# A change to a kernel

A Trainium2 kernel in raw Bass for eight cores. Each change is traced through the code before it is run; then its result is given, and at the end why.

## The inputs

From the reference program:

~~~python
kernel_name = 'mk_decoder_preln_d1_seqx_r8_8889a7'
~~~

The reference program's inputs, by name, type and shape, before any split over the cores:

~~~text
x: float32 [8, 256, 256]
ctx_2048: float32 [8, 1601, 256]
L0_attn_Wq: float32 [256, 2048]
L0_attn_Wk: float32 [256, 512]
L0_attn_Wv: float32 [256, 512]
L0_attn_Wo: float32 [2048, 256]
L0_xattn_q_w: float32 [256, 256]
L0_xattn_q_b: float32 [256]
L0_xattn_k_w: float32 [256, 256]
L0_xattn_k_b: float32 [256]
L0_xattn_v_w: float32 [256, 256]
L0_xattn_v_b: float32 [256]
L0_xattn_k_img_w: float32 [256, 256]
L0_xattn_k_img_b: float32 [256]
L0_xattn_v_img_w: float32 [256, 256]
L0_xattn_v_img_b: float32 [256]
L0_xattn_o_w: float32 [256, 256]
L0_xattn_o_b: float32 [256]
L0_xattn_norm_q_w: float32 [256]
L0_xattn_norm_k_w: float32 [256]
L0_xattn_norm_k_img_w: float32 [256]
L0_ffn_Wr: float32 [256, 8]
L0_ffn_Wg: float32 [8, 256, 256]
L0_ffn_Wu: float32 [8, 256, 256]
L0_ffn_Wd: float32 [8, 256, 256]
~~~

## The kernel

This version passes the check below. Parts that the changes do not touch are left out, as marked.

~~~python
import concourse.bass as bass
from concourse import mybir
from contextlib import ExitStack
F32 = mybir.dt.float32
BF16 = mybir.dt.bfloat16
F32R = mybir.dt.float32r
I32 = mybir.dt.int32
ALU = mybir.AluOpType
ACT = mybir.ActivationFunctionType
X_AXIS = mybir.AxisListType.X
P = 128
CORES, S, D = 8, 256, 256
NT = S // P
FT = D // P
LN_EPS, RMS_EPS = 1e-5, 1e-6
HQ, HKV, HD, WIN = 16, 4, 128, 64
NBLK = S // WIN
NSTEP = NBLK * 2
P_RING = 4
NH, XD = 16, 16
N_TXT, N_IMG = 1344, 257
NKEY = N_TXT + N_IMG
KT_TILES = -(-NKEY // P)
LAST = NKEY - (KT_TILES - 1) * P
MIX = N_TXT // P
HALF = N_TXT - MIX * P
NG = 4
HH = NH // 2
PHASES = [(0, 0), (1, 0), (0, 1), (1, 1)]
NPH = len(PHASES)
XSTEP = NPH * KT_TILES
PARTS = [(0, 0), (1, 0), (2, 0), (0, 1), (1, 1), (0, 2), (1, 2)]
QSLOT = [(0, 3), (3, 5), (5, 7)]
NPART = len(PARTS)
KROWS = XD * NPART
XROWS = KROWS + 2
MAXN = N_TXT // 3
MAX_CHUNKS = [(0, MAXN), (MAXN, MAXN), (2 * MAXN, MAXN), (N_TXT, N_IMG)]
NCHK = len(MAX_CHUNKS)
NO_SCORE = -3e38
XP_RING = 3
KW_RING = 3
CHUNKS = [(0, 2), (2, 4), (4, 6), (6, 8), (8, 10), (10, 11), (11, 13)]
NCH = len(CHUNKS)
NORM_BATCHES = [(0, 6), (6, 13)]
VW = XD + 1
E, F = 8, 256
W_RING = 4
W_RAW = 2
NEWTON = 3
def kinds_of(t):
    return [(0, 0, P)] if t < MIX else [(0, 0, HALF), (1, HALF, P)] if t == MIX else [(1, 0, key_count(t))]
def chunk_of(t):
    return next((j, t - t0) for j, (t0, t1) in enumerate(CHUNKS) if t0 <= t < t1)
def v_slots(t):
    return (t,) if t < MIX else (MIX, MIX + 1) if t == MIX else (t + 1,)
def key_count(t):
    return LAST if t == KT_TILES - 1 else P
def chunk_keys(j):
    return CHUNKS[j][0] * P, min(CHUNKS[j][1] * P, NKEY)
def key_kinds(j):
    k0, k1 = chunk_keys(j)
    return [(w, max(k0, a), min(k1, b)) for w, a, b in ((0, 0, N_TXT), (1, N_TXT, NKEY)) if max(k0, a) < min(k1, b)]
COPIED = [(0, 2, 3, 5, 6), (3,), (3,), (3,)]
COPIES = [(ph, h) for ph in range(NPH) for h in COPIED[ph]]
def maxima(ph):
    out, behind = [], []
    for h in range(HH):
        units = [("mx", ph, h, c) for c in range(NCHK)]
        out += units[:2] + behind + units[2:]
        behind = [("hm", ph, h)] if h in COPIED[ph] else []
    return out + behind
FRONT = [(("ak", 0), 0), (("ak", 1), 1), (("aq", 0), 1), (("aq", 1), 1), (("ak", 2), 1), (("ak", 3), 2), (("vt", 0), 1), (("vt", 1), 0),
         (("aq", 2), 1), (("aq", 3), 2), (("aq", 4), 1), (("kind",), 0), (("aq", 5), 1), (("aq", 6), 0), (("aq", 7), 0)]
class Context:
    def __init__(self):
        self.made, self.squared = 0, 0
        self.after = [(6, g) for g in ([("kr", 0)], [], [("sc", 0)], [("kt", 0), ("sc", 1), ("ks", 0)],
                                       [("kp", 0), ("kt", 1), ("sc", 2), ("ks", 1)], [("kp", 1), ("kt", 2), ("ks", 2)])]
        self.after += [(13, g) for g in ([("kr", 1), ("kp", 2)], [], [("sc", 3)], [("kt", 3), ("sc", 4)],
                                         [("ks", 3), ("kt", 4), ("sc", 5)], [("ks", 4), ("kt", 5), ("kp", 3), ("sc", 6)],
                                         [("ks", 5), ("kt", 6), ("kp", 4)], [("ks", 6), ("kp", 5)],
                                         [("kp", 6), ("krow",)] + [("kd", g) for g in range(NG)])]
    def product(self):
        t = self.made
        self.made += 1
        j, i = chunk_of(t)
        last = t + 1 == CHUNKS[j][1]
        return [("kv", t)] + self.squares(t) + ([("ct", j + 2)] if last and j + 2 < NCH else [])
    def squares(self, until):
        out = [("sq", t) for t in range(self.squared, until)]
        self.squared = until
        return out
    def next(self):
        if not self.after or self.after[0][0] > self.made:
            return []
        need, group = self.after.pop(0)
        return (self.squares(need) if self.squared < need else []) + group
def schedule():
    context = Context()
    ev = [("ln",), ("ct", 0)] + context.product() + [("xt",), ("ct", 1)]
# ... lines 102 to 106 left out
    def some(n):
        return [early.pop(0) for _ in range(min(n, len(early)))]
    behind = {3: [("o", 0, 0), ("o", 0, 1)], 4: [("o", 0, 2), ("o", 0, 3), ("x1", 0)], 5: [("xa", 0), ("xT", 0)], 6: [("q", 0), ("qsq", 0)],
              7: [("qr", 0)]}
    for i in range(-2, NSTEP):
# ... lines 112 to 114 left out
        ev += [("e", i + 1)] if 0 <= i + 1 < NSTEP else []
        ev += [("t", i)] if i >= 0 else []
        ev += [("v", i - 1)] if i >= 1 and i != 4 else []
        ev += context.next() + behind.get(i, [])
    while context.after:
        ev += context.next()
    ev += [("o", 1, 0), ("o", 1, 1), ("v", NSTEP - 1), ("qx", 0, 0), ("qx", 0, 1)]
    ev += [("o", 1, 2), ("qx", 0, 2), ("qx", 0, 3)] + some(8) + [("o", 1, 3)] + some(4) + [("x1", 1)]
    ev += some(5) + [("xa", 1)] + some(2) + [("xT", 1)] + some(2) + [("q", 1), ("qsq", 1)]
    ev += some(len(early)) + [("mred", 0), ("mpost", 0), ("qr", 1), ("wd", 0), ("wd", 1), ("wrd",), ("xb", 0), ("xb", 1)]
    mid = {s: [] for s in range(XSTEP)}
    end = {s: [] for s in range(XSTEP + 1)}
    for ph in range(1, NPH):
        s0, s1 = max(0, KT_TILES * (ph - 1) - 3), KT_TILES * ph - 3
        units = maxima(ph)
        for i, e in enumerate(units):
            at, part = divmod(i * (s1 - s0) * 3 // len(units), 3)
            (mid if part == 0 else end)[s0 + at].append(e)
        end[s1 - 1] += [("mred", ph)]
        end[s1] += [("mpost", ph)]
    for at, steps in ((2, [("qx", 1, 0), ("qx", 1, 1)]), (4, [("qx", 1, 2), ("qx", 1, 3)])):
        end[at] += steps
    for ph in range(NPH - 1):
        mid[KT_TILES * (ph + 1) + 2] += [("otr", ph)]
    for at, steps in ((30, [("atr", 0)]), (32, [("oproj", 0)]), (33, [("ln3", 0)]), (35, [("cT", 0)])):
        end[at] += steps
    for e, at in ((0, 14), (1, 24), (2, 32), (3, 40)):
        end[at] += [("ws", e), ("wd", e + W_RAW)]
    end[45] += [("wr",)]
    for s in range(XSTEP):
        ev += [("st", s)] + mid[s]
        if s:
            ev += [("pv", s - 1)]
        if s and s % KT_TILES == 0:
            ev += [("oev", s // KT_TILES - 1)]
        ev += end[s]
    ev += [("pv", XSTEP - 1), ("oev", NPH - 1), ("otr", NPH - 1), ("atr", 1), ("oproj", 1), ("ln3", 1), ("cT", 1)]
    for e in range(E + 1):
        if e < E:
            ev += [("gu", e)]
        if e == 0:
            ev += [("router",)]
        if e:
            ev += [("dn", e - 1)]
        if e < E:
            ev += [("hi", e)] + ([("gates",)] if e == 0 else [])
        if e and e - 1 + W_RING < E:
            ev += [("ws", e - 1 + W_RING)]
            if e - 1 + W_RING + W_RAW < E:
                ev += [("wd", e - 1 + W_RING + W_RAW)]
    return ev
SCHEDULE = schedule()
MISC1 = dict.fromkeys(("ct", "kv", "kt", "xT", "q", "qx", "mx", "mpost"), (6, 7))
MISC3 = dict.fromkeys(("mx", "mpost", "xT", "q", "qx", "otr", "atr", "oproj", "cT"), (4, 5, 7))
BANKS = [MISC1 | dict.fromkeys(("xt", "ak", "aq", "vt", "v"), (4, 5)) | {"s": (0, 1), "t": (2, 3)},
         MISC1 | {"v": (4,), "o": (5,), "s": (0, 1), "t": (2, 3), "mx": (0, 1, 2, 3)},
         MISC3 | {"st": (0, 2), "gu": (0, 2), "router": (7,), "dn": (4, 5)}]
O_BANK = 6
def bank_uses():
    used, turn, place, stretch, before = [0] * 8, {}, {}, 0, None
    for e in SCHEDULE:
        if e[0] == ("o", "st")[min(stretch, 1)] and stretch < 2:
            stretch, turn = stretch + 1, {}
            before = list(used)
        e = e[:2] if e[0] == "o" else e
        banks = BANKS[stretch].get(e[0])
        if banks and e not in place:
            k = turn.get(banks, 0)
            turn[banks] = k + 1
# ... lines 184 to 187 left out
PLACE, USED_BEFORE = bank_uses()
def decoder_layer(nc, a, out):
    ctx = ExitStack()
    with ctx:
        def sb(name, shape, dt=F32, stack=ctx):
            return stack.enter_context(nc.sbuf_tensor(name, shape, dt))
        def sem(name):
            return ctx.enter_context(nc.semaphore(name))
        X = sb("X", [P, NT, D])
        ident = sb("ident", [P, P])
        identb = sb("identb", [P, P], BF16)
        stats = sb("stats", [P, NT, 6])
        meanvar = sb("meanvar", [P, NT, 2])
        rstd = sb("rstd", [P, NT])
        newton_v = sb("newton_v", [P, KT_TILES])
        newton_h = sb("newton_h", [P, KT_TILES])
        newton_t = sb("newton_t", [P, KT_TILES])
        newton_y = sb("newton_y", [P, KT_TILES], I32)
        pool_newton = [sb(f"pool_newton_{n}", [P, KT_TILES]) for n in "vt"]
        minus_half = sb("minus_half", [P, KT_TILES])
        xo_w = sb("xo_w", [P, FT, D])
        xo_b = sb("xo_b", [P, D])
        Vc = sb("Vc", [P, KT_TILES + 1, NH, VW])
        ks01_made = sb("ks01_made", [P, 4 * NKEY])
        ks23_wq = sb("ks23_wq", [P, 4 * NKEY])
        KS = [m[:, :].bitcast(BF16).rearrange("p (g h n) -> p g h n", g=2, h=4) for m in (ks01_made, ks23_wq)]
        QS = sb("QS", [P, NG, 4, S], BF16)
        xq_w = sb("xq_w", [P, FT, D])
        xq_b = sb("xq_b", [P, D])
        norm_q = sb("norm_q", [P, D])
        xn = sb("xn", [P, NT, D])
        qraw = sb("qraw", [P, NT, D])
        qres = xn
        qparts = sb("qparts", [P, NT, NH, NPART, XD], BF16)
        sumsq_q = sb("sumsq_q", [P, NT])
        q_rstd = sb("q_rstd", [P, NT])
        xmax = sb("xmax", [P, NPH, HH, NCHK])
        mtop = sb("mtop", [P, 2, HH])
        mneg = sb("mneg", [P, 2 * HH])
        mT = sb("mT", [2 * HH, P], BF16)
        junk = sb("junk", [P, D])
        with ExitStack() as sa:
            XT = sb("XT", [P, FT, S], stack=sa)
            xT = XT
            made = ks01_made
            at = [k * FT * 2 * D for k in range(6)]
            xkv_w = [made[:, at[i]:at[i + 1]].rearrange("p (f n) -> p f n", f=FT) for i in range(2)]
            ctxT = made[:, at[2]:at[3]].rearrange("p (r f n) -> p r f n", r=2, f=FT)
            xkv_b = [made[:, at[3] + 2 * D * i:at[3] + 2 * D * (i + 1)] for i in range(2)]
            wk = made[:, at[4]:at[5]].rearrange("p (f n) -> p f n", f=FT)
            XN = made[:, at[5]:at[5] + NT * D].rearrange("p (t n) -> p t n", t=NT)
            maskf = made[:, at[5] + NT * D:at[5] + NT * D + 3 * P].rearrange("p (m n) -> p m n", m=3)
# ... lines 240 to 243 left out
            VT = wv_vt[:, FT * HKV * HD:].rearrange("p (h n) -> p h n", h=HKV)
            kw = wv_vt[:, 0:KW_RING * FT * 2 * P].rearrange("p (r f n) -> p r f n", r=KW_RING, f=FT)
            wo = sb("wo", [P, HQ, D], stack=sa)
            QT = sb("QT", [P, NBLK, HQ, WIN], stack=sa)
            KT = sb("KT", [P, HKV, S], stack=sa)
            V = sb("V", [P, 3, HKV * HD], stack=sa)
            PA = sb("PA", [P, P_RING, 512], stack=sa)
            PT = sb("PT", [P, 2, 512], stack=sa)
            OT = sb("OT", [P, HQ, S], stack=sa)
# ... lines 253 to 257 left out
            norm_k = sb("norm_k", [P, 2, FT], stack=sa)
            ctxk = sb("ctxk", [P, KT_TILES, D], stack=sa)
            kindf = OT[0:2, :, :].rearrange("p h n -> p (h n)")[:, 0:NKEY]
            kind = qparts[0:2, :, :, :, :].rearrange("p u h i d -> p (u h i d)")[:, 0:NKEY]
            sumsq = sb("sumsq", [P, KT_TILES], stack=sa)
            k_rstd = sb("k_rstd", [P, KT_TILES], stack=sa)
        with ExitStack() as sc:
            attnT = sb("attnT", [P, FT, S], stack=sc)
            XN3 = sb("XN3", [P, NT, D], stack=sc)
            XT3 = sb("XT3", [P, 2, FT, S], F32R, stack=sc)
            silu = sb("silu", [P, 2, FT * S], stack=sc)
            hf = sb("hf", [P, 2, FT * S], stack=sc)
            hT = sb("hT", [P, 2, 2, FT, S], F32R, stack=sc)
            PX = sb("PX", [P, XP_RING, 2, 512], stack=sc)
            Osb = sb("Osb", [P, 2, S], stack=sc)
            copied = sb("copied", [P, 2, NCHK - 1, MAXN], BF16, stack=sc)
            attn = sb("attn", [P, NT, D], stack=sc)
            oinv = sb("oinv", [P, 2, 2, 4], stack=sc)
            otmp = sb("otmp", [P, 2, 2, 64], stack=sc)
            wr = sb("wr", [P, FT, E], stack=sc)
            wrp = sb("wrp", [P, 2, FT, E], F32R, stack=sc)
            tri = sb("tri", [P, E, E], stack=sc)
            w3 = sb("w3", [P, W_RAW, 3, FT, F], stack=sc)
            w3p = sb("w3p", [P, W_RING, 2, 3, FT, F], F32R, stack=sc)
            logit = sb("logit", [P, NT, E], stack=sc)
            prob = sb("prob", [P, NT, E], stack=sc)
            beats = sb("beats", [P, NT, E, E], stack=sc)
            ties = sb("ties", [P, NT, E, E], stack=sc)
            rank = sb("rank", [P, NT, E], stack=sc)
            gate = sb("gate", [P, NT, E], stack=sc)
            top = sb("top", [P, NT], stack=sc)
            topsum = sb("topsum", [P, NT], stack=sc)
        psum = ctx.enter_context(nc.psum_tensor("psum", [P, 8, 512], F32))
        bank = [psum[:, b, :] for b in range(8)]
        bank_full = [sem(f"bank_full{b}") for b in range(8)]
        bank_free = [sem(f"bank_free{b}") for b in range(8)]
        chain, pool_chain = sem("chain"), sem("pool_chain")
        load_x, load_ident, load_mask = sem("load_x"), sem("load_ident"), sem("load_mask")
        load_k, load_v, load_o = sem("load_k"), sem("load_v"), sem("load_o")
        load_q = [sem(f"load_q{q}") for q in range(4)]
        load_kind, load_norm, load_xq, load_xo = sem("load_kind"), sem("load_norm"), sem("load_xq"), sem("load_xo")
        load_xkv = [sem("load_xkv_txt"), sem("load_xkv_img")]
        ctx_loaded = [sem(f"ctx_loaded{i}") for i in range(4)]
        const_ready = sem("const_ready")
        sums_cleared = sem("sums_cleared")
        v_init = sem("v_init")
        kind_cast, kind_rows = sem("kind_cast"), sem("kind_rows")
        xn_ready = sem("xn_ready")
        a_negmax, a_norm = sem("a_negmax"), sem("a_norm")
        sq_done, k_root, k_scaled = sem("sq_done"), sem("k_root"), sem("k_scaled")
        k_first, k_second, k_split = sem("k_first"), sem("k_second"), sem("k_split")
        ks_loaded = [sem(f"ks_loaded{g}") for g in range(NG)]
        b_xn, x_biased = sem("b_xn"), sem("x_biased")
        b_stats, b_root, q_root = sem("b_stats"), sem("b_root"), sem("q_root")
        qsq_done, q_parts, q_copied = sem("qsq_done"), sem("q_parts"), sem("q_copied")
        copied_part, copied_max = sem("copied_part"), sem("copied_max")
        mneg_ready, m_rows = sem("mneg_ready"), sem("m_rows")
        pv_done, o_evac, attn_part = sem("pv_done"), sem("o_evac"), sem("attn_part")
        load_w = [sem(f"load_w{i}") for i in range(W_RAW)]
        load_r, wr_split = sem("load_r"), sem("wr_split")
        w_hi, w_lo = sem("w_hi"), sem("w_lo")
        c_xn, c_xhi, c_shift, c_exp = sem("c_xn"), sem("c_xhi"), sem("c_shift"), sem("c_exp")
        c_silu, c_hhi, c_hlo = sem("c_silu"), sem("c_hhi"), sem("c_hlo")
        stored = sem("stored")
        block = ctx.enter_context(nc.Block())
        def wait_full(eng, *e):
            b, n = PLACE[e]
            eng.wait_ge(bank_full[b], n + 1)
        def wait_read(eng, *e):
            b, n = PLACE[e]
            eng.wait_ge(bank_free[b], n + 1)
        def wait_all_read(eng, steps):
            last = {}
            for e in steps:
                b, n = PLACE[e]
                last[b] = max(last.get(b, 0), n + 1)
            for b, n in sorted(last.items()):
                eng.wait_ge(bank_free[b], n)
        def link_on(eng, semaphore):
            count = [0]
            def link(ins):
                count[0] += 1
                ins.then_inc(semaphore, 1)
                eng.wait_ge(semaphore, count[0])
            return link
        @block.sync
        def _(sp):
            def load_heads(w, n, h0, h1, done):
                sp.dma_start(w[:, :, h0 * HD:h1 * HD],
                             a[n][:, h0 * HD:h1 * HD].rearrange("(f p) n -> p f n", p=P)).then_inc(done, 16)
            def wt(name):
                return a[name].rearrange("(f p) n -> p f n", p=P)
            c_ = a["ctx"]
            def load_text(t0, t1, done):
                sp.dma_start(ctxk[:, t0:t1, :], c_[N_IMG + t0 * P:N_IMG + t1 * P, :].rearrange("(t p) d -> p t d", p=P)).then_inc(done, 16)
# ... lines 353 to 355 left out
            def load_kv(i, s):
                sp.dma_start(xkv_w[i][:, :, 0:D], wt(f"wT_k{s}")).then_inc(load_xkv[i], 16)
                sp.dma_start(xkv_w[i][:, :, D:2 * D], wt(f"wT_v{s}")).then_inc(load_xkv[i], 16)
                sp.dma_start(xkv_b[i][:, 0:D], a[f"L0_xattn_k{s}_b"].partition_broadcast(P)).then_inc(load_xkv[i], 16)
                sp.dma_start(xkv_b[i][:, D:2 * D], a[f"L0_xattn_v{s}_b"].partition_broadcast(P)).then_inc(load_xkv[i], 16)
# ... lines 361 to 366 left out
            load_kv(1, "_img")
            sp.dma_start(ctxk[0:HALF, MIX, :], c_[N_IMG + MIX * P:NKEY, :]).then_inc(ctx_loaded[3], 16)
            sp.dma_start(ctxk[HALF:P, MIX, :], c_[0:P - HALF, :]).then_inc(ctx_loaded[3], 16)
            sp.dma_start(ctxk[:, MIX + 1, :], c_[P - HALF:2 * P - HALF, :]).then_inc(ctx_loaded[3], 16)
# ... lines 371 to 386 left out
            for e in SCHEDULE:
                kind_, arg = e[0], e[1:]
                if kind_ == "krow":
                    sp.wait_ge(kind_cast, 1)
                    wait_all_read(sp, [("kv", t) for t in range(KT_TILES)])
                    wait_all_read(sp, [("ak", k) for k in range(2)])
                    sp.wait_ge(k_split, NCH)
                    for half in range(2):
                        sp.dma_start(KS[half][KROWS:XROWS, :, :, :].rearrange("p g h n -> p (g h) n"),
                                     kind.unsqueeze(1).to_broadcast([2, NH // 2, NKEY])).then_inc(kind_rows, 16)
                elif kind_ == "kd":
                    g = arg[0]
# ... lines 399 to 409 left out
                elif kind_ == "wd":
# ... lines 411 to 415 left out
                    if ex >= W_RAW:
                        sp.wait_ge(w_lo, ex - W_RAW + 1)
                    for j, n in enumerate(("L0_ffn_Wg", "L0_ffn_Wu", "L0_ffn_Wd")):
                        sp.dma_start(w3[:, ex % W_RAW, j, :, :], a[n][ex].rearrange("(f p) n -> p f n", p=P)).then_inc(load_w[ex % W_RAW], 16)
            wait_read(sp, "dn", E - 1)
            sp.dma_start(out.rearrange("(t p) d -> p t d", p=P), X[:, :, :]).then_inc(stored, 16)
            sp.wait_ge(stored, 16)
        @block.tensor
        def _(pe):
            def product(dst, stationary, moving, first, last):
                for k, (s_, m_) in enumerate(((0, 0), (0, 1), (1, 0))):
                    mm = pe.matmul(dst, stationary(s_), moving(m_), start=first and k == 0, stop=last and k == 2)
                return mm
            def project(dst, w, head):
                for f in range(FT):
                    mm = pe.matmul(dst, w[:, f, head * HD:(head + 1) * HD], XT[:, f, :], start=(f == 0), stop=(f == FT - 1))
                return mm
            pe.wait_ge(load_ident, 16)
            OBv = bank[O_BANK].rearrange("p (k q) -> p k q", k=2)
            for e in SCHEDULE:
# ... lines 436 to 448 left out
                elif kind_ == "ak":
                    k = arg[0]
                    if k == 0:
                        wait_read(pe, "xt")
                    pe.wait_ge(load_k if k < 2 else load_v, 16)
                    for u in range(2):
                        mm = project(dst[:, u * S:(u + 1) * S], wk if k < 2 else wv, 2 * (k % 2) + u)
# ... lines 456 to 513 left out
                elif kind_ == "ct":
                    j = arg[0]
                    pe.wait_ge(ctx_loaded[(0, 1, 2, 2, 2, 3, 3)[j]], 64 if j >= 5 else 16)
                    for f in range(FT):
                        for i, t in enumerate(range(*CHUNKS[j])):
# ... lines 519 to 591 left out
                elif kind_ == "pv":
# ... lines 593 to 596 left out
                    if s == 0:
                        pe.wait_ge(bank_free[O_BANK], USED_BEFORE[O_BANK])
                        wait_all_read(pe, [("kv", k) for k in range(KT_TILES)])
                    if t == 0 and ph:
                        pe.wait_ge(o_evac, ph)
                    wait_read(pe, "st", s)
                    for v in v_slots(t):
                        for h in range(HH):
# ... lines 605 to 623 left out
                elif kind_ == "oproj":
                    u = arg[0]
                    pe.wait_ge(load_xo, 32)
                    wait_read(pe, "atr", u)
                    for f in range(FT):
                        mm = pe.matmul(dst[:, 0:D], attnT[:, f, u * P:(u + 1) * P], xo_w[:, f, :], start=(f == 0), stop=(f == FT - 1))
                    mm.then_inc(done, 1)
                elif kind_ == "cT":
                    u = arg[0]
                    pe.wait_ge(c_xn, u + 1)
                    for f in range(FT):
                        mm = pe.transpose(dst[:, f * P:(f + 1) * P], XN3[:, u, f * P:(f + 1) * P], ident[:, :])
                    mm.then_inc(done, 1)
                elif kind_ == "router":
                    pe.wait_ge(wr_split, 2)
                    for t in range(NT):
                        for f in range(FT):
                            mm = product(dst[:, t * E:(t + 1) * E], lambda p: XT3[:, p, f, t * P:(t + 1) * P],
                                         lambda p: wrp[:, p, f, :], f == 0, f == FT - 1)
                    mm.then_inc(done, 1)
                elif kind_ == "gu":
                    ex = arg[0]
                    if ex == 0:
                        wait_all_read(pe, [("cT", u) for u in range(NT)])
                    pe.wait_ge(w_lo, ex + 1)
                    for j in range(2):
                        for m in range(FT):
                            for f in range(FT):
                                mm = product(bank[b + j][:, m * S:(m + 1) * S], lambda p: w3p[:, ex % W_RING, p, j, f, m * P:(m + 1) * P],
                                             lambda p: XT3[:, p, f, :], f == 0, f == FT - 1)
                    mm.then_inc(done, 1)
                elif kind_ == "dn":
                    ex = arg[0]
                    pe.wait_ge(c_hlo, ex + 1)
                    for t in range(NT):
                        for m in range(FT):
                            mm = product(dst[:, t * D:(t + 1) * D], lambda p: hT[:, ex % 2, p, m, t * P:(t + 1) * P],
                                         lambda p: w3p[:, ex % W_RING, p, 2, m, :], m == 0, m == FT - 1)
                    mm.then_inc(done, 1)
        @block.scalar
        def _(act):
            act.wait_ge(sums_cleared, 2)
            for e in SCHEDULE:
                kind_, arg = e[0], e[1:]
                if e in PLACE:
                    b, n = PLACE[e]
                    src, done = bank[b], bank_free[b]
                    src_f = src.rearrange("p (f n) -> p f n", f=FT)
                if kind_ == "xt":
                    wait_full(act, *e)
                    act.activation(XT[:, :, :], src_f, ACT.Copy).then_inc(done, 1)
                elif kind_ == "kind":
                    act.wait_ge(load_kind, 16)
                    act.activation(kind, kindf, ACT.Copy).then_inc(kind_cast, 1)
                elif kind_ == "aq":
                    k = arg[0]
                    wait_full(act, *e)
                    act.activation(QT[:, :, 2 * k:2 * k + 2, :].rearrange("p b h q -> p h b q"),
                                   src.rearrange("p (h b q) -> p h b q", h=2, b=NBLK), ACT.Copy).then_inc(done, 1)
                elif kind_ == "e":
                    i = arg[0]
                    b, n = PLACE["s", i]
                    src, done = bank[b], bank_free[b]
                    act.wait_ge(a_negmax, i + 1)
                    if i >= P_RING:
                        wait_full(act, "t", i - P_RING)
                    for q in range(4):
                        ins = act.activation(PA[:, i % P_RING, q * P:(q + 1) * P], src[:, q * P:(q + 1) * P], ACT.Exp,
                                             bias=negmax[:, i % P_RING, q:q + 1], scale=1.0 / HD,
                                             accum_out=rowsum[:, i % P_RING, q:q + 1])
                    ins.then_inc(done, 1)
                elif kind_ == "t":
                    i = arg[0]
                    wait_full(act, *e)
                    if i >= 2:
                        wait_full(act, "v", i - 2)
                    act.activation(PT[:, i % 2, :], src, ACT.Copy).then_inc(done, 1)
                elif kind_ == "ct":
                    k0, k1 = chunk_keys(arg[0])
                    wait_full(act, *e)
                    act.activation(ctxT[:, arg[0] % 2, :, 0:k1 - k0], src_f[:, :, 0:k1 - k0], ACT.Copy).then_inc(done, 1)
                elif kind_ == "sq":
                    t = arg[0]
# ... lines 707 to 711 left out
                elif kind_ == "kt":
# ... lines 713 to 717 left out
                    for w, s0, s1 in key_kinds(j):
                        for f in range(FT):
                            part = src_f[:, f, s0 - k0:s1 - k0]
                            ins = act.activation(kp[:, 0, f, s0:s1], part, ACT.Copy, scale=norm_k[:, w, f:f + 1])
                    ins.then_inc(k_first, 1)
                elif kind_ == "kp":
                    j = arg[0]
                    k0, k1 = chunk_keys(j)
                    wait_read(act, "kt", j)
                    act.activation(kp[:, 1, :, k0:k1], kw[:, j % KW_RING, :, 0:k1 - k0], ACT.Copy).then_inc(k_second, 1)
                elif kind_ == "xT":
                    u = arg[0]
                    wait_full(act, *e)
                    act.activation(xT[:, :, u * P:(u + 1) * P], src[:, 0:D].rearrange("p (f n) -> p f n", f=FT), ACT.Copy).then_inc(done, 1)
                elif kind_ == "qsq":
                    u = arg[0]
                    wait_read(act, "q", u)
                    if u == 0:
                        act.wait_ge(sq_done, KT_TILES)
                    else:
                        act.wait_ge(qsq_done, u)
                    act.activation(junk[:, :], qraw[:, u, :], ACT.Square, accum_out=sumsq_q[:, u:u + 1]).then_inc(qsq_done, 1)
                elif kind_ == "qr":
                    u = arg[0]
                    for i, (s0, s1) in enumerate(QSLOT):
                        act.wait_ge(q_parts, 3 * u + i + 1)
                        act.activation(qparts[:, u, :, s0 + 1:s1, :],
                                       qparts[:, u, :, s0:s0 + 1, :].to_broadcast([P, NH, s1 - s0 - 1, XD]), ACT.Copy).then_inc(q_copied, 1)
                elif kind_ == "qx":
                    u, g = arg
                    wait_full(act, *e)
                    act.activation(QS[0:KROWS, g, :, u * P:(u + 1) * P], src[0:KROWS, :].rearrange("p (h n) -> p h n", h=4),
                                   ACT.Copy).then_inc(done, 1)
                elif kind_ == "mx" and arg[:2] in COPIES and arg[2] < NCHK - 1:
                    i = COPIES.index(arg[:2])
                    wait_full(act, *e)
                    if i >= 2:
                        act.wait_ge(copied_max, i - 1)
                    act.activation(copied[:, i % 2, arg[2], :], src[:, 0:MAXN], ACT.Copy).then_inc(done, 1)
                elif kind_ == "st":
                    s = arg[0]
                    kn = key_count(s % KT_TILES)
                    wait_full(act, *e)
                    if s >= XP_RING:
                        act.wait_ge(pv_done, s - XP_RING + 1)
                    act.activation(PX[0:kn, s % XP_RING, :, :], psum[0:kn, b:b + 2, :], ACT.Exp, scale=float(XD) ** -0.5).then_inc(done, 1)
                elif kind_ == "oev":
                    g = arg[0]
                    act.wait_ge(pv_done, KT_TILES * (g + 1))
                    if g:
                        wait_full(act, "otr", g - 1)
                    act.activation(Osb[:, :, :], bank[O_BANK].rearrange("p (k q) -> p k q", k=2), ACT.Copy).then_inc(o_evac, 1)
                elif kind_ == "atr":
                    wait_full(act, *e)
                    act.activation(attnT[:, :, arg[0] * P:(arg[0] + 1) * P], src[:, 0:D].rearrange("p (f n) -> p f n", f=FT), ACT.Copy).then_inc(done, 1)
                elif kind_ == "wr":
                    act.wait_ge(load_r, 32)
                    act.activation(wrp[:, 0, :, :], wr[:, :, :], ACT.Copy).then_inc(wr_split, 1)
                elif kind_ == "ws" and arg[0] >= W_RING:
                    ex = arg[0]
                    act.wait_ge(load_w[ex % W_RAW], 48 * (ex // W_RAW + 1))
                    wait_full(act, "dn", ex - W_RING)
                    act.activation(w3p[:, ex % W_RING, 0, :, :, :], w3[:, ex % W_RAW, :, :, :], ACT.Copy).then_inc(w_hi, 1)
                elif kind_ == "cT":
                    wait_full(act, *e)
                    act.activation(XT3[:, 0, :, arg[0] * P:(arg[0] + 1) * P], src[:, 0:D].rearrange("p (f n) -> p f n", f=FT), ACT.Copy).then_inc(c_xhi, 1)
                elif kind_ == "router":
                    act.wait_ge(c_shift, 1)
                    act.activation(prob[:, :, :], logit[:, :, :], ACT.Exp).then_inc(c_exp, 1)
                elif kind_ == "gu":
                    ex = arg[0]
                    wait_full(act, *e)
                    act.activation(silu[:, ex % 2, :], bank[b], ACT.Silu).then_inc(c_silu, 1)
                elif kind_ == "hi":
                    ex = arg[0]
                    wait_read(act, "gu", ex)
                    if ex >= 2:
                        wait_full(act, "dn", ex - 2)
                    act.activation(hT[:, ex % 2, 0, :, :], hf[:, ex % 2, :].rearrange("p (m n) -> p m n", m=FT), ACT.Copy).then_inc(c_hhi, 1)
        @block.vector
        def _(dve):
# ... lines 799 to 816 left out
            def layer_norm(tiles, dst):
                t0, t1 = tiles[0], tiles[-1] + 1
                for t in tiles:
                    ins = dve.bn_stats(stats[:, t, :], X[:, t, :])
                link(ins)
                for t in tiles:
                    ins = dve.bn_aggr(meanvar[:, t, :], stats[:, t, :])
                link(ins)
                inverse_root(meanvar[:, t0:t1, 1], 1.0, LN_EPS, len(tiles), rstd[:, t0:t1])
                for t in tiles:
                    ins = dve.tensor_scalar(dst[:, t, :], X[:, t, :], meanvar[:, t, 0:1], rstd[:, t:t + 1], ALU.subtract, ALU.mult)
                return ins
# ... lines 829 to 831 left out
            for e in SCHEDULE:
# ... lines 833 to 855 left out
                elif kind_ == "n":
# ... lines 857 to 859 left out
                    pv = PA[:, r, :].rearrange("p (q k) -> p q k", q=4)
                    dve.tensor_tensor(pv, pv, rowinv[:, r, :].unsqueeze(2).to_broadcast([P, 4, P]), ALU.mult).then_inc(a_norm, 1)
                elif kind_ == "v":
                    blk, j = divmod(arg[0], 2)
# ... lines 864 to 873 left out
                elif kind_ == "kv":
# ... lines 875 to 880 left out
                    for v, (i, r0, r1) in zip(v_slots(t), kinds_of(t)):
                        dve.tensor_tensor(ctxk[r0:r1, t, :], src[r0:r1, 0:D], xkv_b[i][r0:r1, 0:D], ALU.add)
                        ins = dve.tensor_tensor(Vc[r0:r1, v, :, 0:XD], src[r0:r1, D:2 * D].rearrange("p (h d) -> p h d", d=XD),
                                                xkv_b[i][r0:r1, D:2 * D].rearrange("p (h d) -> p h d", d=XD), ALU.add)
                    ins.then_inc(done, 1)
                elif kind_ == "sc":
                    t0, t1 = CHUNKS[arg[0]]
                    dve.wait_ge(k_root, 1 + next(i for i, (_, until) in enumerate(NORM_BATCHES) if t1 <= until))
                    for t in range(t0, t1):
                        kn = key_count(t)
                        ins = dve.tensor_scalar(ctxk[0:kn, t, :], ctxk[0:kn, t, :], k_rstd[0:kn, t:t + 1], None, ALU.mult)
                    ins.then_inc(k_scaled, 1)
                elif kind_ == "ks":
                    j = arg[0]
# ... lines 895 to 901 left out
                    for w, s0, s1 in key_kinds(j):
                        for f in range(FT):
                            ins = dve.scalar_tensor_tensor(out=kw[:, j % KW_RING, f, s0 - k0:s1 - k0], in0=src_f[:, f, s0 - k0:s1 - k0],
                                                           scalar=norm_k[:, w, f:f + 1], in1=kp[:, 0, f, s0:s1], op0=ALU.mult, op1=ALU.subtract)
                    ins.then_inc(done, 1)
                elif kind_ == "x1":
                    u = arg[0]
# ... lines 909 to 911 left out
                elif kind_ == "xa":
                    u = arg[0]
                    dve.wait_ge(b_root, u + 1)
                    dve.tensor_scalar(xn[:, u, :], X[:, u, :], meanvar[:, u, 0:1], rstd[:, u:u + 1], ALU.subtract, ALU.mult).then_inc(b_xn, 1)
                elif kind_ == "q":
                    u = arg[0]
                    wait_full(dve, *e)
                    dve.tensor_tensor(qraw[:, u, :], src[:, 0:D], xq_b[:, :], ALU.add).then_inc(done, 1)
                elif kind_ == "qr":
# ... lines 921 to 933 left out
                    dve.wait_ge(q_parts, 3 * u + 2)
                    dve.tensor_tensor(part[2], res, part[1], ALU.subtract).then_inc(q_parts, 1)
                elif kind_ == "mx":
                    ph, h, c = arg
# ... lines 938 to 959 left out
                elif kind_ == "otr":
# ... lines 961 to 964 left out
                    for kd in range(2):
                        ins = dve.tensor_tensor(otmp[:, kd, :, :].rearrange("p g (h d) -> p g h d", h=4), ov[:, kd, :, :, 0:XD],
                                                oinv[:, kd, :, :].unsqueeze(3).to_broadcast([P, 2, 4, XD]), ALU.mult)
                    ins.then_inc(done, 1)
                    wait_read(dve, *e)
                    dve.tensor_tensor(attn[:, qt, P * half:P * (half + 1)], otmp[:, 0, :, :].rearrange("p g n -> p (g n)"),
# ... lines 971 to 976 left out
                elif kind_ == "ln3":
                    wait_read(dve, "oproj", arg[0])
                    layer_norm([arg[0]], XN3).then_inc(c_xn, 1)
                elif kind_ == "cT":
                    u = arg[0]
                    dve.wait_ge(c_xhi, u + 1)
                    dve.tensor_tensor(XT3[:, 1, :, u * P:(u + 1) * P], src[:, 0:D].rearrange("p (f n) -> p f n", f=FT),
                                      XT3[:, 0, :, u * P:(u + 1) * P].bitcast(F32), ALU.subtract).then_inc(done, 1)
                elif kind_ == "router":
                    wait_full(dve, *e)
                    lv = src[:, 0:NT * E].rearrange("p (t e) -> p t e", e=E)
                    link(dve.tensor_reduce(top[:, :], lv, X_AXIS, ALU.max))
                    dve.tensor_tensor(logit[:, :, :], lv, top[:, :].unsqueeze(2).to_broadcast([P, NT, E]), ALU.subtract).then_inc(c_shift, 1)
                elif kind_ == "gates":
                    dve.wait_ge(c_exp, 1)
# ... lines 992 to 1004 left out
                elif kind_ == "gu":
                    ex = arg[0]
                    dve.wait_ge(c_silu, ex + 1)
                    if ex >= 2:
                        dve.wait_ge(c_hlo, ex - 1)
                    dve.tensor_tensor(hf[:, ex % 2, :], silu[:, ex % 2, :], bank[b + 1], ALU.mult).then_inc(done, 1)
                elif kind_ == "hi":
                    ex = arg[0]
                    dve.wait_ge(c_hhi, ex + 1)
                    dve.tensor_tensor(hT[:, ex % 2, 1, :, :], hf[:, ex % 2, :].rearrange("p (m n) -> p m n", m=FT),
                                      hT[:, ex % 2, 0, :, :].bitcast(F32), ALU.subtract).then_inc(c_hlo, 1)
                elif kind_ == "dn":
                    ex = arg[0]
                    wait_full(dve, *e)
                    if ex:
                        wait_read(dve, "dn", ex - 1)
                    for t in range(NT):
                        ins = dve.scalar_tensor_tensor(out=X[:, t, :], in0=src[:, t * D:(t + 1) * D], scalar=gate[:, t, ex:ex + 1],
                                                       in1=X[:, t, :], op0=ALU.mult, op1=ALU.add)
                    ins.then_inc(done, 1)
        @block.gpsimd
        def _(pool):
            link = link_on(pool, pool_chain)
            def inverse_root(src, scale, eps, y):
                n = y.shape[1]
                v, t = (k[:, 0:n] for k in pool_newton)
                link(pool.tensor_scalar(v, src, scale, eps, ALU.mult, ALU.add))
                link(pool.tensor_tensor(y, v, minus_half[:, 0:n], ALU.pow))
                link(pool.tensor_tensor(t, y, y, ALU.mult))
                link(pool.tensor_tensor(t, t, v, ALU.mult))
                link(pool.tensor_scalar(t, t, -0.5, 1.5, ALU.mult, ALU.add))
                return pool.tensor_tensor(y, y, t, ALU.mult)
            link(pool.memset(minus_half[:, :], -0.5))
            pool.memset(Vc[:, :, :, :], 1.0).then_inc(v_init, 1)
            pool.wait_ge(v_init, 1)
            pool.memset(Vc[HALF:P, MIX, :, :], 0.0).then_inc(v_init, 1)
            pool.wait_ge(v_init, 2)
            pool.memset(Vc[0:HALF, MIX + 1, :, :], 0.0).then_inc(v_init, 1)
            pool.wait_ge(load_ident, 16)
            pool.wait_ge(load_mask, 16)
            pool.tensor_copy(identb[:, :], ident[:, :])
            for m in range(4):
                ins = pool.tensor_copy(mask[:, :, m, :], maskf[:, :, :])
            ins.then_inc(const_ready, 1)
            for e in SCHEDULE:
                kind_, arg = e[0], e[1:]
                if kind_ == "kr":
                    t0, t1 = NORM_BATCHES[arg[0]]
                    pool.wait_ge(sq_done, t1)
                    inverse_root(sumsq[:, t0:t1], 1.0 / D, RMS_EPS, k_rstd[:, t0:t1]).then_inc(k_root, 1)
                elif kind_ == "x1":
                    u = arg[0]
                    pool.wait_ge(b_stats, u + 1)
                    inverse_root(meanvar[:, u, 1:2], 1.0, LN_EPS, rstd[:, u:u + 1]).then_inc(b_root, 1)
                elif kind_ == "qsq":
                    u = arg[0]
                    pool.wait_ge(qsq_done, u + 1)
                    inverse_root(sumsq_q[:, u:u + 1], 1.0 / D, RMS_EPS, q_rstd[:, u:u + 1]).then_inc(q_root, 1)
                elif kind_ == "kp":
                    j = arg[0]
                    k0, k1 = chunk_keys(j)
                    pool.wait_ge(k_second, j + 1)
                    pool.tensor_tensor(kp[:, 2, :, k0:k1], kw[:, j % KW_RING, :, 0:k1 - k0], kp[:, 1, :, k0:k1], ALU.subtract).then_inc(k_split, 1)
                elif kind_ == "xb":
                    u = arg[0]
                    pool.wait_ge(b_xn, u + 1)
                    pool.wait_ge(load_xo, 32)
                    pool.tensor_tensor(X[:, u, :], X[:, u, :], xo_b[:, :], ALU.add).then_inc(x_biased, 1)
                elif kind_ == "wr":
                    pool.wait_ge(wr_split, 1)
                    pool.tensor_tensor(wrp[:, 1, :, :], wr[:, :, :], wrp[:, 0, :, :].bitcast(F32), ALU.subtract).then_inc(wr_split, 1)
                elif kind_ == "ws":
                    ex = arg[0]
                    if ex < W_RING:
                        pool.wait_ge(load_w[ex % W_RAW], 48 * (ex // W_RAW + 1))
                        pool.tensor_copy(w3p[:, ex % W_RING, 0, :, :, :], w3[:, ex % W_RAW, :, :, :]).then_inc(w_hi, 1)
                    pool.wait_ge(w_hi, ex + 1)
                    pool.tensor_tensor(w3p[:, ex % W_RING, 1, :, :, :], w3[:, ex % W_RAW, :, :, :],
                                       w3p[:, ex % W_RING, 0, :, :, :].bitcast(F32), ALU.subtract).then_inc(w_lo, 1)
def kernel(**inputs):
    import numpy as _np
    import concourse.bacc as _bacc
    from concourse.bass_utils import run_bass_kernel_spmd as _run
    def constants():
        r = _np.arange(P)[:, None] % WIN
        k = _np.arange(P)[None, :]
        own = (k < WIN) & (k <= r)
        std = (k >= r + 1) & (k <= r + WIN)
        swap = ((k < WIN) & (k <= r)) | ((k >= WIN) & (k - WIN >= r + 1))
        mask = _np.stack([_np.where(m, 0.0, -1e30) for m in (own, std, swap)], 1).astype(_np.float32)
        tri = _np.broadcast_to(_np.tril(_np.ones((E, E), _np.float32), -1), (P, E, E))
        kinds = _np.zeros((2, NKEY), _np.float32)
        kinds[0, :N_TXT] = 1.0
        kinds[1, N_TXT:] = 1.0
        return {"c_ident": _np.eye(P, dtype=_np.float32), "c_mask": mask, "c_tri": _np.ascontiguousarray(tri), "c_kind": kinds}
    data = {n: _np.asarray(v) for n, v in inputs.items()}
    for n in ("k_w", "k_b", "k_img_w", "k_img_b", "norm_k_w", "norm_k_img_w"):
        v = data[f"L0_xattn_{n}"]
        data[f"L0_xattn_{n}"] = v.reshape(NG, 4, XD, -1).transpose(0, 2, 1, 3).reshape(v.shape)
    for n in ("q", "k", "v", "k_img", "v_img", "o"):
        data[f"wT_{n}"] = data.pop(f"L0_xattn_{n}_w").T
    x, context = data.pop("x"), data.pop("ctx_2048")
    data.update(constants())
    shared = {n: _np.ascontiguousarray(v) for n, v in data.items()}
    in_maps = []
    for c in range(CORES):
        core = dict(shared, x=_np.ascontiguousarray(x[c]), ctx=_np.ascontiguousarray(context[c]))
        in_maps.append({f"in_{n}": v for n, v in core.items()})
    nc = _bacc.Bacc("TRN2", target_bir_lowering=False, num_devices=1)
    aps = {n[3:]: nc.dram_tensor(n, v.shape, mybir.dt.from_np(v.dtype), kind="ExternalInput").ap() for n, v in in_maps[0].items()}
    out = nc.dram_tensor("out_x", (S, D), F32, kind="ExternalOutput").ap()
    decoder_layer(nc, aps, out)
    r = _run(nc, in_maps, core_ids=list(range(CORES)))
    return _np.stack([r.results[c]["out_x"] for c in range(CORES)])
~~~

## The check

Each version is built for the chip and then run in the instruction-level simulator with its race detector on. The run must end, and the outputs must be finite and agree with the reference within bounds. A version can fail by a data race, a semaphore race, a deadlock, NaN or inf, wrong values, a read of memory that it has not written, or a refusal by the build. The simulator fills memory that was never written with NaN and refuses most reads of bytes that still belong to an earlier tile.

## Change 1, to the kernel above

~~~diff
--- before.py
+++ after.py
@@ -45,7 +45,7 @@
 NORM_BATCHES = [(0, 6), (6, 13)]
 VW = XD + 1
 E, F = 8, 256
-W_RING = 4
+W_OWN = 4
 W_RAW = 2
 NEWTON = 3
 def kinds_of(t):
@@ -138,7 +138,7 @@
         mid[KT_TILES * (ph + 1) + 2] += [("otr", ph)]
     for at, steps in ((30, [("atr", 0)]), (32, [("oproj", 0)]), (33, [("ln3", 0)]), (35, [("cT", 0)])):
         end[at] += steps
-    for e, at in ((0, 14), (1, 24), (2, 32), (3, 40)):
+    for e, at in ((0, 9), (1, 17), (2, 25), (3, 33), (4, 40), (5, 45)):
         end[at] += [("ws", e), ("wd", e + W_RAW)]
     end[45] += [("wr",)]
     for s in range(XSTEP):
@@ -148,7 +148,7 @@
         if s and s % KT_TILES == 0:
             ev += [("oev", s // KT_TILES - 1)]
         ev += end[s]
-    ev += [("pv", XSTEP - 1), ("oev", NPH - 1), ("otr", NPH - 1), ("atr", 1), ("oproj", 1), ("ln3", 1), ("cT", 1)]
+    ev += [("pv", XSTEP - 1), ("oev", NPH - 1), ("ws", 6), ("otr", NPH - 1), ("atr", 1), ("ws", 7), ("oproj", 1), ("ln3", 1), ("cT", 1)]
     for e in range(E + 1):
         if e < E:
             ev += [("gu", e)]
@@ -158,10 +158,6 @@
             ev += [("dn", e - 1)]
         if e < E:
             ev += [("hi", e)] + ([("gates",)] if e == 0 else [])
-        if e and e - 1 + W_RING < E:
-            ev += [("ws", e - 1 + W_RING)]
-            if e - 1 + W_RING + W_RAW < E:
-                ev += [("wd", e - 1 + W_RING + W_RAW)]
     return ev
 SCHEDULE = schedule()
 MISC1 = dict.fromkeys(("ct", "kv", "kt", "xT", "q", "qx", "mx", "mpost"), (6, 7))
@@ -208,8 +204,13 @@
         xo_w = sb("xo_w", [P, FT, D])
         xo_b = sb("xo_b", [P, D])
         Vc = sb("Vc", [P, KT_TILES + 1, NH, VW])
-        ks01_made = sb("ks01_made", [P, 4 * NKEY])
-        ks23_wq = sb("ks23_wq", [P, 4 * NKEY])
+        with ExitStack() as sk:
+            ks01_made = sb("ks01_made", [P, 4 * NKEY], stack=sk)
+            ks23_wq = sb("ks23_wq", [P, 4 * NKEY], stack=sk)
+        w3p = []
+        for i in range(2):
+            w3p += [sb(f"w3p{W_OWN + 2 * i + k}", [P, 2, 3, FT, F], F32R) for k in range(2)]
+            sb(f"w3p_rest{i}", [P, 4 * NKEY - 4 * 3 * FT * F])
         KS = [m[:, :].bitcast(BF16).rearrange("p (g h n) -> p g h n", g=2, h=4) for m in (ks01_made, ks23_wq)]
         QS = sb("QS", [P, NG, 4, S], BF16)
         xq_w = sb("xq_w", [P, FT, D])
@@ -278,7 +279,7 @@
             wrp = sb("wrp", [P, 2, FT, E], F32R, stack=sc)
             tri = sb("tri", [P, E, E], stack=sc)
             w3 = sb("w3", [P, W_RAW, 3, FT, F], stack=sc)
-            w3p = sb("w3p", [P, W_RING, 2, 3, FT, F], F32R, stack=sc)
+            w3p = [sb(f"w3p{k}", [P, 2, 3, FT, F], F32R, stack=sc) for k in range(W_OWN)] + w3p
             logit = sb("logit", [P, NT, E], stack=sc)
             prob = sb("prob", [P, NT, E], stack=sc)
             beats = sb("beats", [P, NT, E, E], stack=sc)
@@ -315,7 +316,7 @@
         pv_done, o_evac, attn_part = sem("pv_done"), sem("o_evac"), sem("attn_part")
         load_w = [sem(f"load_w{i}") for i in range(W_RAW)]
         load_r, wr_split = sem("load_r"), sem("wr_split")
-        w_hi, w_lo = sem("w_hi"), sem("w_lo")
+        w_hi, w_late, w_lo = sem("w_hi"), sem("w_late"), sem("w_lo")
         c_xn, c_xhi, c_shift, c_exp = sem("c_xn"), sem("c_xhi"), sem("c_shift"), sem("c_exp")
         c_silu, c_hhi, c_hlo = sem("c_silu"), sem("c_hhi"), sem("c_hlo")
         stored = sem("stored")
@@ -649,7 +650,7 @@
                     for j in range(2):
                         for m in range(FT):
                             for f in range(FT):
-                                mm = product(bank[b + j][:, m * S:(m + 1) * S], lambda p: w3p[:, ex % W_RING, p, j, f, m * P:(m + 1) * P],
+                                mm = product(bank[b + j][:, m * S:(m + 1) * S], lambda p: w3p[ex][:, p, j, f, m * P:(m + 1) * P],
                                              lambda p: XT3[:, p, f, :], f == 0, f == FT - 1)
                     mm.then_inc(done, 1)
                 elif kind_ == "dn":
@@ -658,7 +659,7 @@
                     for t in range(NT):
                         for m in range(FT):
                             mm = product(dst[:, t * D:(t + 1) * D], lambda p: hT[:, ex % 2, p, m, t * P:(t + 1) * P],
-                                         lambda p: w3p[:, ex % W_RING, p, 2, m, :], m == 0, m == FT - 1)
+                                         lambda p: w3p[ex][:, p, 2, m, :], m == 0, m == FT - 1)
                     mm.then_inc(done, 1)
         @block.scalar
         def _(act):
@@ -773,11 +774,11 @@
                 elif kind_ == "wr":
                     act.wait_ge(load_r, 32)
                     act.activation(wrp[:, 0, :, :], wr[:, :, :], ACT.Copy).then_inc(wr_split, 1)
-                elif kind_ == "ws" and arg[0] >= W_RING:
+                elif kind_ == "ws" and arg[0] >= W_OWN + 2:
                     ex = arg[0]
                     act.wait_ge(load_w[ex % W_RAW], 48 * (ex // W_RAW + 1))
-                    wait_full(act, "dn", ex - W_RING)
-                    act.activation(w3p[:, ex % W_RING, 0, :, :, :], w3[:, ex % W_RAW, :, :, :], ACT.Copy).then_inc(w_hi, 1)
+                    wait_full(act, "st", XSTEP - 1)
+                    act.activation(w3p[ex][:, 0, :, :, :], w3[:, ex % W_RAW, :, :, :], ACT.Copy).then_inc(w_late, 1)
                 elif kind_ == "cT":
                     wait_full(act, *e)
                     act.activation(XT3[:, 0, :, arg[0] * P:(arg[0] + 1) * P], src[:, 0:D].rearrange("p (f n) -> p f n", f=FT), ACT.Copy).then_inc(c_xhi, 1)
@@ -1075,12 +1076,18 @@
                     pool.tensor_tensor(wrp[:, 1, :, :], wr[:, :, :], wrp[:, 0, :, :].bitcast(F32), ALU.subtract).then_inc(wr_split, 1)
                 elif kind_ == "ws":
                     ex = arg[0]
-                    if ex < W_RING:
+                    if ex < W_OWN + 2:
                         pool.wait_ge(load_w[ex % W_RAW], 48 * (ex // W_RAW + 1))
-                        pool.tensor_copy(w3p[:, ex % W_RING, 0, :, :, :], w3[:, ex % W_RAW, :, :, :]).then_inc(w_hi, 1)
-                    pool.wait_ge(w_hi, ex + 1)
-                    pool.tensor_tensor(w3p[:, ex % W_RING, 1, :, :, :], w3[:, ex % W_RAW, :, :, :],
-                                       w3p[:, ex % W_RING, 0, :, :, :].bitcast(F32), ALU.subtract).then_inc(w_lo, 1)
+                        if ex >= W_OWN:
+                            wait_full(pool, "st", KT_TILES * (NPH - 1) - 1)
+                        pool.tensor_copy(w3p[ex][:, 0, :, :, :], w3[:, ex % W_RAW, :, :, :]).then_inc(w_hi, 1)
+                        pool.wait_ge(w_hi, ex + 1)
+                    else:
+                        pool.wait_ge(w_late, ex - W_OWN - 1)
+                    for j in range(3):
+                        ins = pool.tensor_tensor(w3p[ex][:, 1, j, :, :], w3[:, ex % W_RAW, j, :, :],
+                                                 w3p[ex][:, 0, j, :, :].bitcast(F32), ALU.subtract)
+                    ins.then_inc(w_lo, 1)
 def kernel(**inputs):
     import numpy as _np
     import concourse.bacc as _bacc
~~~

### Trace

1. The diff, hunk by hunk.
 - `W_RING = 4` becomes `W_OWN = 4`.
 - `schedule`: `ws` 0 to 5 go to `end` 9, 17, 25, 33, 40, 45, each followed by `wd` e+2. `ws` 6 follows `oev` 3 and `ws` 7 follows `atr` 1. The FFN-loop `ws`/`wd` block goes.
 - Allocation: `ks01_made` and `ks23_wq` go into a stack `sk` that closes at once. `w3p4` to `w3p7` and two `w3p_rest` tensors follow in `ctx`.
 - `w3p` becomes a list of eight tensors, 0 to 3 in `sc`.
 - New semaphore `w_late`.
 - PE `gu` and `dn` index `w3p[ex]`.
 - ACT makes the high part for ex 6 and 7, waiting on `st` 51 and incrementing `w_late`.
 - Pool makes the high part for ex 0 to 5, with a wait on `st` 38 for 4 and 5, and writes the low part in three instructions.

2. Names and count. `w3p = [...W_OWN...] + w3p` evaluates the old list on the right, so the order is 0,1,2,3,4,5,6,7. Every printed `W_RING` use is replaced. Lines 411 to 415 of `wd` and parts of `schedule` and `bank_uses` are left out. The `ws` events are 0 to 7 once each. The `wd` events are 0 and 1 early, then 2 to 7, so removing the block drops no load.

3. Layout. One old tensor is 4·1601·4 = 25616 bytes per partition. One `w3p` tensor is 2·3·2·256·4 = 12288 bytes, two are 24576, and the rest is (6404 − 6144)·4 = 1040, giving 25616. So `w3p4` and `w3p5` lie over `ks01_made` (`KS[0]`), and `w3p6` and `w3p7` over `ks23_wq` (`KS[1]`). Padding to 32 bytes gives 25632 both ways (24576 + 1056). Later addresses do not move. In `sc`, four tensors of 12288 replace one of 49152, so total space is unchanged. The starts are multiples of four, as the Trainium skill's SBUF page asks of fp32 operands.

4. Does `st` 38 end every read of `KS[0]`? `KT_TILES` is 13, so steps 0-12, 13-25, 26-38 and 39-51 are phases 0 to 3. The question is whether an entry of `PHASES` is (half, query tile) or the reverse. `maxima(1)` starts at s0 = 0 with its first units near step 0, while `("qx", 1, 0)` is only in `end[2]`. Phase 1 therefore cannot use query tile 1. `oproj` 0 sits at `end[32]`, after `otr` 1 at `mid[28]`, so phases 0 and 1 complete tile 0. Entries are (half, tile): half 0 is in phases 0 and 2, half 1 in phases 1 and 3. `KS[0]` holds groups 0 and 1, eight heads, which is half 0. Its last score reads are in `st` 38. The maxima for phase 2 end by step 23, and those for phase 3 read half 1.

5. The wait for ex 4 and 5: `wait_full(pool, "st", KT_TILES * (NPH - 1) - 1)` is `st` 38. It waits on a `bank_full` count that PE raises. The TensorE page states that matmuls start and end in program order, so every earlier read of `KS[0]` is finished. For 6 and 7, ACT waits on `st` 51, the final score step and last reader of `KS[1]`. Closed.

6. KS rows reach only partition 113 (`XROWS` = 114), while `w3p4` covers 128. What last touched partitions 114-127? There the old users are `xkv_w`, `ctxT`, `wk`, `XN`, `maskf` and `xkv_b`. PE reads of them precede `st` 38 on the same queue. DVE reads of `xkv_b` in `kv` end with `bank_free`, and PE at `pv` 0 has `wait_all_read(pe, [("kv", k) ...])`. Pool itself read `maskf`, and `const_ready` is raised after it. `pv` 0 comes long before `st` 38. The writers fed those PE, DVE or Pool reads. The `kd` DMAs write only KS rows; PE's waits for them are among the left-out lines, but those same bytes are read by `mx` and `st`. No gap shows.

7. Moving `ws` 0 from `end[14]` to `end[9]`: does an earlier write to `w3p0` hit an `sa` buffer? Pool has no other event between those places, only `xb`, `ws` and `wr` in this region. The gate is still `load_w[0] >= 48`, behind `wd` 0, which has not moved. The same holds for `ws` 1, behind `wd` 1, and `ws` 2 and 3 come after both on Pool.

8. Raw slots by number. `wd` 2 waits `w_lo >= 1`, `wd` 6 waits 5, `wd` 7 waits 6. Waits on `load_w[0]` are 48, 96 and 144 on Pool for 0, 2 and 4, and 192 on ACT for 6. Each next load starts only after the earlier slot's `w_lo`, so no mixture of two loads can meet a count. Pool ex 6 has no `load_w` wait, but `w_late >= 1` comes from ACT, which had waited for 192. Ex 7 needs `w_late >= 2`. Each of `w_hi` and `w_late` has one incrementing engine: `w_hi` ends at 6, with Pool waits 1 to 6.

9. Three low-part instructions and one increment on j = 2: is `w_lo` early for j = 0 and 1? The GPSIMD page warns that consecutive Pool instructions are no barrier between cores. Here each core is FIFO, and completion of the third needs all eight cores, so all have finished the first two. The three are disjoint and read high parts already guarded by `w_hi` or `w_late`. The operands are SBUF only, with shape [128, 2, 256].

10. Deadlock. `wd` 2 now blocks SP at `end[9]`, ahead of `mpost` 1 at `end[10]`. It needs Pool's `ws` 0, which needs only `wd` 0, so it resolves. `wd` 4 at 25 needs `w_lo` 3 and `wd` 5 at 33 needs 4; neither depends on a later SP event. `wd` 6 at 40 needs `ws` 4, hence `st` 38, and `mpost` 3 at 36 is already past. `wd` 7 needs `ws` 5, with `load_w[1] >= 144` from loads 1, 3 and 5. ACT's `wr` at 45 follows no weight wait. ACT's `ws` 6 needs `wd` 6 and `st` 51, both earlier. `ws` 7 needs `wd` 7. Pool at `ws` 6 waits for ACT, which waits for nothing later on Pool. There is no cycle.

11. Consumption. `gu` ex waits `w_lo >= ex + 1`, and `dn` ex follows `gu` ex on PE. No expert slot is written twice, so the removed `wait_full(act, "dn", ex - W_RING)` has nothing left to guard. All 3072 elements of each half are written by name before the read, and `w3p_rest` is never read. `ws` and `wd` hold no bank in `BANKS`, so `PLACE` stays.

12. Weighing. No fault was found. The riskiest new access is Pool's copy into `w3p[4]` over `KS[0]`, closed by the wait on `st` 38 and the phase order of step 4. The overlay depends on the stack giving equal addresses, which the byte sum supports. Residual doubt lies in the left-out lines. The forecast is a pass.

Verdict before the run: it passes the check (chance of passing: 89 in 100).

### Result

The version passed the check. It also gave the right result on a Trainium2 chip.

## Why change 1 passed

A near version failed with a semaphore race:

~~~text
SemaphoreRace: Activation (I-2755) increments semaphore 175:w_hi from 6 to 7 and is not ordered after Pool (I-3665)'s wait for it >= 6, which can be met by Pool (I-3663) (incremented it to 6) and also by this update: on hardware the wait may pass after either.
~~~

From that version to this one:

~~~diff
--- before.py
+++ after.py
@@ -317,5 +317,5 @@
         load_w = [sem(f"load_w{i}") for i in range(W_RAW)]
         load_r, wr_split = sem("load_r"), sem("wr_split")
-        w_hi, w_lo = sem("w_hi"), sem("w_lo")
+        w_hi, w_late, w_lo = sem("w_hi"), sem("w_late"), sem("w_lo")
         c_xn, c_xhi, c_shift, c_exp = sem("c_xn"), sem("c_xhi"), sem("c_shift"), sem("c_exp")
         c_silu, c_hhi, c_hlo = sem("c_silu"), sem("c_hhi"), sem("c_hlo")
@@ -779,5 +779,5 @@
                     act.wait_ge(load_w[ex % W_RAW], 48 * (ex // W_RAW + 1))
                     wait_full(act, "st", XSTEP - 1)
-                    act.activation(w3p[ex][:, 0, :, :, :], w3[:, ex % W_RAW, :, :, :], ACT.Copy).then_inc(w_hi, 1)
+                    act.activation(w3p[ex][:, 0, :, :, :], w3[:, ex % W_RAW, :, :, :], ACT.Copy).then_inc(w_late, 1)
                 elif kind_ == "cT":
                     wait_full(act, *e)
@@ -1082,5 +1082,7 @@
                             wait_full(pool, "st", KT_TILES * (NPH - 1) - 1)
                         pool.tensor_copy(w3p[ex][:, 0, :, :, :], w3[:, ex % W_RAW, :, :, :]).then_inc(w_hi, 1)
-                    pool.wait_ge(w_hi, ex + 1)
+                        pool.wait_ge(w_hi, ex + 1)
+                    else:
+                        pool.wait_ge(w_late, ex - W_OWN - 1)
                     for j in range(3):
                         ins = pool.tensor_tensor(w3p[ex][:, 1, j, :, :], w3[:, ex % W_RAW, j, :, :],
~~~

Change 1 lets two engines make high parts close together: Pool for experts 0 to 5, ACT for 6 and 7. ACT's expert 6 needs `st` 51 and `load_w[0]` at 192. That load needs only `w_lo >= 5`, Pool's work on expert 4, so nothing holds ACT until Pool has passed its wait for expert 5.

The near version had ACT increment `w_hi` too. Its message names that pair: Pool's wait for 6 can be met by Pool's own update or by Activation's. If ACT came first, the count could reach 6 with expert 5's copy unfinished. The rule is the message's: an increment able to meet a wait must, when another increment was meant, be ordered after the wait or after the increments that the wait counts.

Here `.then_inc(w_late, 1)` and `pool.wait_ge(w_late, ex - W_OWN - 1)` leave each semaphore one incrementing engine. `w_hi` counts 1 to 6 on Pool, `w_late` 1 to 2 on ACT.

The kernel before the change shared `w_hi` safely. ACT's expert 4 waited for `dn` 0; PE reached that after `router` and `pe.wait_ge(wr_split, 2)`. Pool gives the second `wr_split` increment after its wait for `w_hi >= 4`.

The overlay holds through the waits on `st` 38 and `st` 51.

The trace in hindsight. The forecast was right. Step 8 decided it: "Each of `w_hi` and `w_late` has one incrementing engine". It did not show that ACT could overtake Pool, and step 12 ranked the overlay as riskier.

Step 11 is false in "All 3072 elements of each half": a half is 3·2·256 = 1536; 3072 is both halves.

Step 6 assumed what the left-out `kd` lines write and did not go through the earlier users of `ks23_wq`; step 10 rested on left-out SP lines for `mpost`. The pass settles these for the simulator, and the chip gave the right result in its run.

To carry over. When a change shifts which engine makes some of a ring's parts, check that each count a consumer waits for can be reached only by the intended increments; removing a slot-reuse wait can also remove the ordering that made a shared semaphore safe.
